# A change to a kernel

A Trainium2 kernel in Tile for eight cores. Each change is traced through the code before it is run; then its result is given, and at the end why.

## The inputs

From the reference program:

~~~python
kernel_name = 'mk_conv_preact_d2_conv_nchw256_r2_dc9fe8'
~~~

The reference program's inputs, by name, type and shape, before any split over the cores:

~~~text
x: bfloat16 [2, 128, 128, 128]
L0_conv_Wa: bfloat16 [128, 128]
L0_conv_ba: bfloat16 [128]
L0_conv_Wb: bfloat16 [128, 128]
L0_conv_bb: bfloat16 [128]
L0_conv_Wg: bfloat16 [128, 128]
L0_conv_bg: bfloat16 [128]
L0_conv_Wo: bfloat16 [128, 128]
L0_conv_bo: bfloat16 [128]
L1_conv_w_off: bfloat16 [18, 128, 3, 3]
L1_conv_b_off: bfloat16 [18]
L1_conv_w_def: bfloat16 [128, 128, 3, 3]
~~~

## The kernel

This version passes the check below. Lines that stand in the diff are not repeated here, as marked.

~~~python
from concourse import bass, mybir
from concourse.masks import make_identity
BF = mybir.dt.bfloat16
F32 = mybir.dt.float32
ACT = mybir.ActivationFunctionType
ALU = mybir.AluOpType
H = 128
W = 128
# ... lines 9 to 23 stand in the diff
    nc = tc.nc
    x = ins["x"]
    out = outs[0]
    with (
        tc.sbuf_pool(name="const", bufs=1) as const,
        tc.sbuf_pool(name="keep", bufs=1) as keep,
        tc.psum_pool(name="psum", bufs=1) as psum,
    ):
        def ps_f(name):
# ... lines 33 to 288 stand in the diff
~~~

## The check

Each version is built for the chip and then run in the instruction-level simulator with its race detector on. The run must end, and the outputs must be finite and agree with the reference within bounds. A version can fail by a data race, a semaphore race, a deadlock, NaN or inf, wrong values, a read of memory that it has not written, or a refusal by the build. The simulator fills memory that was never written with NaN and refuses most reads of bytes that still belong to an earlier tile. Tile gives a tile its slot at its first write; tiles of one tag take their slots in the order in which the code first writes them, while other ready work may be reordered; a deadlock over slots is found when the kernel is built.

## Change 1, to the kernel above

~~~diff
--- before.py
+++ after.py
@@ -9,15 +9,17 @@
 C = 128
 CL = 16
 RQ = 32
-HALO = 3
-RS = RQ + 2 * HALO
-NST = 4
-RT = RS + NST
-ZW = 3 + 132 + 3
+RS = RQ + 6
+ZW = 138
 NBX = 22
+NB = 23
+GB = 4 * NB
+ZPB = 10 * NB + 2
 NCLS = 24
 WIN = 120
+MTS = 153
 RAD = 2
+EPS = 1e-5
 def input_shard_spec():
     return {"x": (None, ("core_a", "core_b", "hbm"), None, None)}
 def kernel(tc, ins, outs):
@@ -33,256 +35,400 @@
             return psum.tile([128, 512], F32, name=name, tag="f", bufs=5)
         def ps_t(name):
             return psum.tile([128, 1024], BF, name=name, tag="t", bufs=3)
-        ident = const.tile([128, 128], BF, name="ident")
-        make_identity(nc, ident[:])
         stage0 = tc.sbuf_pool(name="stage0", bufs=1)
         s0 = stage0.__enter__()
         xin = s0.tile([128, 2, CL, W], BF, name="xin")
-        qs = [nc.sync, nc.scalar]
         for g in range(4):
             for b in range(2):
-                qs[b].dma_start(
+                nc.sync.dma_start(
                     out=xin[:, b, 4 * g:4 * g + 4, :],
                     in_=x[b, 4 * g:4 * g + 4, :, :].rearrange("c h w -> h c w"),
                 )
         wts = const.tile([128, 4, 128], BF, name="wts")
-        for i, n in enumerate(["Wa", "Wb", "Wg", "Wo"]):
-            nc.gpsimd.dma_start(out=wts[:, i, :], in_=ins["L0_conv_" + n][:, :])
         bias = const.tile([128, 3], BF, name="bias")
+        bbc = const.tile([128, 128], BF, name="bbc")
+        boff = const.tile([1, 18], BF, name="boff")
+        w18 = s0.tile([18, C, 9], BF, name="w18")
+        wdn = s0.tile([128, C, 9], BF, name="wdn")
+        for i, n in enumerate(["Wa", "Wg", "Wb"]):
+            nc.scalar.dma_start(out=wts[:, i, :], in_=ins["L0_conv_" + n][:, :])
         for i, n in enumerate(["ba", "bg", "bo"]):
-            nc.gpsimd.dma_start(out=bias[:, i:i + 1], in_=ins["L0_conv_" + n][:].unsqueeze(1))
-        bbc = const.tile([128, 128], BF, name="bbc")
-        nc.gpsimd.dma_start(out=bbc[:], in_=ins["L0_conv_bb"][:].partition_broadcast(128))
-        wl = tc.sbuf_pool(name="wl", bufs=1)
-        wlp = wl.__enter__()
-        w18 = wlp.tile([18, C, 9], BF, name="w18")
-        nc.gpsimd.dma_start(out=w18[:], in_=ins["L1_conv_w_off"][:, :, :, :].rearrange("j c a b -> j c (a b)"))
-        wdn = wlp.tile([128, C, 9], BF, name="wdn")
-        nc.gpsimd.dma_start(out=wdn[:], in_=ins["L1_conv_w_def"][:, :, :, :].rearrange("o c a b -> o c (a b)"))
-        boff = const.tile([1, 18], BF, name="boff")
-        nc.gpsimd.dma_start(out=boff[:], in_=ins["L1_conv_b_off"][:].unsqueeze(0))
-        z = keep.tile([128, RS, ZW], BF, name="z")
-        nc.gpsimd.memset(z[:], 0.0)
-        x1c = keep.tile([128, RQ, W], BF, name="x1c")
-        osb = keep.tile([128, RQ, W], BF, name="osb")
-        mts = [keep.tile([88, 24, 146], BF, name="mt%d" % i) for i in range(3)]
-        for t in mts:
-            nc.gpsimd.memset(t[:], 0.0)
+            nc.scalar.dma_start(out=bias[:, i:i + 1], in_=ins["L0_conv_" + n][:].unsqueeze(1))
+        nc.scalar.dma_start(out=bbc[:], in_=ins["L0_conv_bb"][:].partition_broadcast(128))
+        nc.scalar.dma_start(out=wts[:, 3, :], in_=ins["L0_conv_Wo"][:, :])
+        nc.sync.dma_start(out=w18[:], in_=ins["L1_conv_w_off"][:, :, :, :].rearrange("j c a b -> j c (a b)"))
+        nc.sync.dma_start(out=boff[:], in_=ins["L1_conv_b_off"][:].unsqueeze(0))
+        nc.sync.dma_start(out=wdn[:], in_=ins["L1_conv_w_def"][:, :, :, :].rearrange("o c a b -> o c (a b)"))
+        ident = const.tile([128, 128], BF, name="ident")
+        make_identity(nc, ident[:])
         ones = const.tile([128, 128], F32, name="ones")
         nc.vector.memset(ones[:], 1.0 / 128.0)
+        warm = const.tile([128, 1], BF, name="warm")
+        nc.vector.memset(warm[:], 0.0)
+        nc.scalar.activation(warm[:], warm[:], ACT.Sigmoid)
+        mts = [keep.tile([GB, NCLS * MTS], BF, name="mt%d" % i) for i in range(2)]
+        for t in mts:
+            nc.vector.memset(t[:], 0.0)
         e0 = const.tile([128, 128], BF, name="e0")
         nc.vector.memset(e0[:], 0.0)
         nc.vector.memset(e0[0:1, :], 1.0)
-        brow = const.tile([128, NCLS, 18], BF, name="brow")
-        nc.vector.memset(brow[:], 0.0)
-        nc.vector.tensor_copy(brow[0:1, :, :], boff[:].unsqueeze(1).to_broadcast([1, NCLS, 18]))
+        z = keep.tile([128, 40, ZW], BF, name="z")
+        zp = keep.tile([128, 24, ZPB], BF, name="zp")
+        x1c = keep.tile([128, RQ, W], BF, name="x1c")
+        osb = keep.tile([128, RQ, W], BF, name="osb")
+        x1t = s0.tile([128, 3 + 2 * H + 3, CL], BF, name="x1t")
         dcol = const.tile([128, 5], F32, name="dcol")
+        mhalf = const.tile([128, 8], F32, name="mhalf")
+        nc.gpsimd.memset(mhalf[:], -0.5)
         for d in range(5):
             nc.gpsimd.memset(dcol[:, d:d + 1], float(RAD - d))
-        mhalf = const.tile([128, 8], F32, name="mhalf")
-        nc.gpsimd.memset(mhalf[:], -0.5)
-        woff = const.tile([128, 9, 18], BF, name="woff")
-        pt = ps_t("pw")
-        for k in range(9):
-            nc.tensor.transpose(pt[:, k * 18:(k + 1) * 18], w18[:, :, 8 - k], ident[0:18, 0:18])
-        nc.vector.tensor_copy(woff[:].rearrange("c k j -> c (k j)"), pt[:, 0:162])
-        wd = const.tile([128, 9, 128], BF, name="wd")
-        for h in range(2):
-            pt = ps_t("pw")
-            n = 5 if h == 0 else 4
-            for k in range(n):
-                nc.tensor.transpose(pt[:, k * 128:(k + 1) * 128], wdn[:, :, h * 5 + k], ident[:])
-            nc.vector.tensor_copy(wd[:, h * 5:h * 5 + n, :].rearrange("c k o -> c (k o)"), pt[:, 0:n * 128])
-        x1t = s0.tile([128, 2, CL, 3 + H + 3], BF, name="x1t")
-        nc.gpsimd.memset(x1t[:, :, :, 0:3], -1.0e30)
-        nc.gpsimd.memset(x1t[:, :, :, 131:134], -1.0e30)
-        send = s0.tile([128, 8, RT, CL], BF, name="send")
-        recv = s0.tile([128, 8, RT, CL], BF, name="recv")
-        stat2 = keep.tile([128, 8, 2], F32, name="stat2")
+        nc.gpsimd.memset(x1t[:, 0:3, :], 0.0)
+        nc.gpsimd.memset(x1t[:, 259:262, :], 0.0)
+        recv = s0.tile([128, 8, RS * CL], BF, name="recv")
+        NSR = 8
+        ssend = s0.tile([128, 8, NSR, CL], BF, name="ssend")
+        srecv = s0.tile([128, 8, NSR * CL], BF, name="srecv")
+        stat1 = const.tile([128, 8, 2], F32, name="stat1")
+        stat2 = const.tile([128, 8, 2], F32, name="stat2")
+        sc1 = const.tile([128, 2, 8], F32, name="sc1")
+        sc2 = const.tile([128, 2, 8], F32, name="sc2")
         with tc.sbuf_pool(name="l0", bufs=2) as l0:
-            def combine(mv, n, eps):
-                st = l0.tile([128, n, 2], F32, name="st%d" % n)
-                nc.vector.tensor_copy(st[:, :, 0:1], mv[:, :, 0:1])
-                nc.vector.tensor_tensor(st[:, :, 1:2], mv[:, :, 0:1], mv[:, :, 0:1], op=ALU.mult)
-                nc.vector.tensor_tensor(st[:, :, 1:2], st[:, :, 1:2], mv[:, :, 1:2], op=ALU.add)
+            def combine(mv, u0, n, sc, negmean):
+                me, va = mv[:, u0:u0 + n, 0], mv[:, u0:u0 + n, 1]
+                sq = l0.tile([128, 8], F32, name="sq")
+                nc.vector.tensor_tensor(sq[:, 0:n], me, me, op=ALU.mult)
+                nc.vector.tensor_tensor(va, sq[:, 0:n], va, op=ALU.add)
                 ps = ps_f("pst")
-                nc.tensor.matmul(ps[:, 0:2 * n], lhsT=ones[:], rhs=st[:].rearrange("p n s -> p (n s)"), start=True, stop=True)
-                gm = l0.tile([128, n, 2], F32, name="gm%d" % n)
-                nc.vector.tensor_copy(gm[:].rearrange("p n s -> p (n s)"), ps[:, 0:2 * n])
-                sc = l0.tile([128, n, 3], F32, name="sc%d" % n)
-                nc.vector.tensor_tensor(sc[:, :, 2:3], gm[:, :, 0:1], gm[:, :, 0:1], op=ALU.mult)
-                nc.vector.tensor_tensor(sc[:, :, 2:3], gm[:, :, 1:2], sc[:, :, 2:3], op=ALU.subtract)
-                nc.vector.tensor_scalar(sc[:, :, 2:3], sc[:, :, 2:3], 0.0, eps, op0=ALU.max, op1=ALU.add)
-                nc.gpsimd.tensor_tensor(sc[:, :, 0], sc[:, :, 2], mhalf[:, 0:n], op=ALU.pow)
-                nc.vector.scalar_tensor_tensor(sc[:, :, 1:2], gm[:, :, 0:1], -1.0, sc[:, :, 0:1], op0=ALU.mult, op1=ALU.mult)
-                return sc
-            for g in range(4):
-                mv = l0.tile([128, 2, 2], F32, name="mv")
+                nc.tensor.matmul(ps[:, 0:2 * n], lhsT=ones[:], rhs=mv[:, u0:u0 + n, :].rearrange("p n s -> p (n s)"), start=True, stop=True)
+                gm = l0.tile([128, 16], F32, name="gm")
+                nc.vector.tensor_copy(gm[:, 0:2 * n], ps[:, 0:2 * n])
+                gv = gm[:, 0:2 * n].rearrange("p (n s) -> p n s", s=2)
+                nc.vector.scalar_tensor_tensor(sq[:, 0:n], gv[:, :, 0], -1.0, gv[:, :, 0], op0=ALU.mult, op1=ALU.mult)
+                nc.vector.scalar_tensor_tensor(sq[:, 0:n], sq[:, 0:n], EPS, gv[:, :, 1], op0=ALU.add, op1=ALU.add)
+                nc.vector.tensor_scalar(sq[:, 0:n], sq[:, 0:n], EPS, None, op0=ALU.max)
+                nc.gpsimd.tensor_tensor(sc[:, 0, u0:u0 + n], sq[:, 0:n], mhalf[:, 0:n], op=ALU.pow)
+                if negmean:
+                    nc.vector.tensor_scalar(sc[:, 1, u0:u0 + n], gv[:, :, 0], -1.0, None, op0=ALU.mult)
+                else:
+                    nc.vector.scalar_tensor_tensor(
+                        sc[:, 1, u0:u0 + n], gv[:, :, 0], -1.0, sc[:, 0, u0:u0 + n], op0=ALU.mult, op1=ALU.mult)
+            def xu(u):
+                return xin[:, u % 2, 4 * (u // 2):4 * (u // 2) + 4, :]
+            def stats1(u):
+                bs = l0.tile([128, 6], F32, name="bs")
+                nc.vector.bn_stats(bs[:], xu(u).rearrange("p c w -> p (c w)"))
+                nc.vector.bn_aggr(stat1[:, u, :], bs[:])
+            live = {}
+            def stage_a(u):
+                ptr = ps_t("ptr")
+                for j in range(4):
+                    nc.tensor.transpose(ptr[:, j * 128:(j + 1) * 128], xu(u)[:, j, :], ident[:])
+                pT = l0.tile([128, 512], BF, name="pT")
+                nc.vector.tensor_scalar(pT[:], ptr[:, 0:512], sc1[:, 0, u:u + 1], sc1[:, 1, u:u + 1], op0=ALU.mult, op1=ALU.add)
+                live[u] = [pT]
+            def stage_b(u):
+                pT, = live[u]
+                pa = ps_f("pa")
+                nc.tensor.matmul(pa[:], lhsT=wts[:, 0, :], rhs=pT[:], start=True, stop=True)
+                pb = ps_f("pb")
+                for j in range(4):
+                    nc.tensor.matmul(pb[:, j * 128:(j + 1) * 128], lhsT=pT[:, j * 128:(j + 1) * 128], rhs=wts[:, 2, :], start=True, stop=True)
+                pg = ps_f("pg")
+                nc.tensor.matmul(pg[:], lhsT=wts[:, 1, :], rhs=pT[:], start=True, stop=True)
+                aT = l0.tile([128, 512], BF, name="aT")
+                nc.scalar.activation(aT[:], pa[:], ACT.Identity, bias=bias[:, 0:1])
+                bm = l0.tile([128, 4, 128], BF, name="bm")
+                pbv = pb[:].rearrange("p (c l) -> p c l", c=4)
+                if u % 2:
+                    nc.scalar.activation(bm[:], pbv, ACT.Copy)
+                else:
+                    nc.vector.tensor_copy(bm[:], pbv)
+                gT = l0.tile([128, 512], BF, name="gT")
+                nc.scalar.activation(gT[:], pg[:], ACT.Sigmoid, bias=bias[:, 1:2])
+                live[u] = [aT, bm, gT]
+            def stage_c(u):
+                aT, bm, gT = live[u]
+                pab = ps_f("pab")
+                nc.tensor.matmul(pab[:], lhsT=bbc[:], rhs=aT[:], start=True, stop=False)
+                for j in range(4):
+                    nc.tensor.matmul(pab[:, j * 128:(j + 1) * 128], lhsT=bm[:, j, :], rhs=aT[:, j * 128:(j + 1) * 128], start=False, stop=(j == 3))
+                m = l0.tile([128, 512], BF, name="m")
+                nc.vector.tensor_tensor(m[:], pab[:], gT[:], op=ALU.mult)
+                live[u] = [m]
+            def stage_d(u):
+                m, = live.pop(u)
+                b, g = u % 2, u // 2
+                po = ps_f("po")
+                nc.tensor.matmul(po[:], lhsT=wts[:, 3, :], rhs=m[:], start=True, stop=False)
+                for j in range(4):
+                    nc.tensor.matmul(po[:, j * 128:(j + 1) * 128], lhsT=xu(u)[:, j, :], rhs=ident[:], start=False, stop=(j == 3))
+                nc.scalar.activation(
+                    x1t[:, 3 + 128 * b:131 + 128 * b, 4 * g:4 * g + 4].rearrange("p h c -> p c h"),
+                    po[:].rearrange("p (c h) -> p c h", c=4), ACT.Identity, bias=bias[:, 2:3])
+                bs2 = l0.tile([128, 6], F32, name="bs2")
+                nc.vector.bn_stats(bs2[:], po[:])
+                nc.vector.bn_aggr(stat2[:, u, :], bs2[:])
+                nc.vector.tensor_tensor(stat2[:, u, 0:1], stat2[:, u, 0:1], bias[:, 2:3], op=ALU.add)
+            for t in range(11):
+                if t == 0:
+                    stats1(0)
+                    stats1(1)
+                    combine(stat1, 0, 2, sc1, False)
+                if t == 1:
+                    for u in range(2, 8):
+                        stats1(u)
+                    combine(stat1, 2, 6, sc1, False)
+                if t >= 2 and t - 2 < 8:
+                    stage_c(t - 2)
+                if t < 8:
+                    stage_a(t)
+                if t >= 1 and t - 1 < 8:
+                    stage_b(t - 1)
+                if t >= 3:
+                    stage_d(t - 3)
+                if t == 8:
+                    combine(stat2, 0, 6, sc2, True)
+            with tc.collective(replica_groups=[list(range(8))], shared_outs=[recv[:], srecv[:]], sems=2) as cc:
+                xs = x1t[:, 0:38, :]
+                src = bass.AP(tensor=xs.tensor, offset=xs.offset, ap=[list(xs.ap[0]), [32 * CL, 8], [1, RS * CL]])
+                inc0 = cc.remote_dma_broadcast_einops(recv[:], src, remote_sem=cc.sems[0], rearrange="R p S f -> S p R f")
+                combine(stat2, 6, 2, sc2, True)
+                nc.gpsimd.memset(ssend[:], 0.0)
                 for b in range(2):
-                    bs = l0.tile([128, 6], F32, name="bs")
-                    nc.vector.bn_stats(bs[:], xin[:, b, 4 * g:4 * g + 4, :].rearrange("p c w -> p (c w)"))
-                    nc.vector.bn_aggr(mv[:, b, :], bs[:])
-                sc = combine(mv, 2, 1e-5)
-                for b in range(2):
-                    ptr = ps_t("ptr")
-                    for j in range(4):
-                        nc.tensor.transpose(ptr[:, j * 128:(j + 1) * 128], xin[:, b, 4 * g + j, :], ident[:])
-                    pT = l0.tile([128, 512], BF, name="pT")
-                    nc.vector.tensor_scalar(pT[:], ptr[:, 0:512], sc[:, b, 0:1], sc[:, b, 1:2], op0=ALU.mult, op1=ALU.add)
-                    pa = ps_f("pa")
-                    nc.tensor.matmul(pa[:], lhsT=wts[:, 0, :], rhs=pT[:], start=True, stop=True)
-                    pb = ps_f("pb")
-                    for j in range(4):
-                        nc.tensor.matmul(pb[:, j * 128:(j + 1) * 128], lhsT=pT[:, j * 128:(j + 1) * 128], rhs=wts[:, 1, :], start=True, stop=True)
-                    pg = ps_f("pg")
-                    nc.tensor.matmul(pg[:], lhsT=wts[:, 2, :], rhs=pT[:], start=True, stop=True)
-                    aT = l0.tile([128, 512], BF, name="aT")
-                    nc.scalar.activation(aT[:], pa[:], ACT.Identity, bias=bias[:, 0:1])
-                    bm = l0.tile([128, 4, 128], BF, name="bm")
-                    nc.vector.tensor_tensor(bm[:], pb[:].rearrange("p (c l) -> p c l", c=4), bbc[:].unsqueeze(1).to_broadcast([128, 4, 128]), op=ALU.add)
-                    gT = l0.tile([128, 512], BF, name="gT")
-                    nc.scalar.activation(gT[:], pg[:], ACT.Sigmoid, bias=bias[:, 1:2])
-                    pab = ps_f("pab")
-                    for j in range(4):
-                        nc.tensor.matmul(pab[:, j * 128:(j + 1) * 128], lhsT=bm[:, j, :], rhs=aT[:, j * 128:(j + 1) * 128], start=True, stop=True)
-                    m = l0.tile([128, 512], BF, name="m")
-                    nc.vector.tensor_tensor(m[:], pab[:], gT[:], op=ALU.mult)
-                    po = ps_f("po")
-                    nc.tensor.matmul(po[:], lhsT=wts[:, 3, :], rhs=m[:], start=True, stop=False)
-                    for j in range(4):
-                        nc.tensor.matmul(po[:, j * 128:(j + 1) * 128], lhsT=xin[:, b, 4 * g + j, :], rhs=ident[:], start=False, stop=(j == 3))
-                    nc.scalar.activation(
-                        x1t[:, b, 4 * g:4 * g + 4, 3:131], po[:].rearrange("p (c h) -> p c h", c=4), ACT.Identity, bias=bias[:, 2:3]
-                    )
-                    bs2 = l0.tile([128, 6], F32, name="bs2")
-                    xs = l0.tile([128, 512], BF, name="xs")
-                    nc.vector.tensor_copy(xs[:].rearrange("p (c h) -> p c h", c=4), x1t[:, b, 4 * g:4 * g + 4, 3:131])
-                    nc.vector.bn_stats(bs2[:], xs[:])
-                    nc.vector.bn_aggr(stat2[:, b * 4 + g, :], bs2[:])
-                    for q in range(4):
-                        nc.gpsimd.tensor_copy(
-                            send[:, b * 4 + q, 0:RS, 4 * g:4 * g + 4],
-                            x1t[:, b, 4 * g:4 * g + 4, 32 * q:32 * q + RS].rearrange("p c h -> p h c"),
-                        )
-            sc2 = combine(stat2, 8, 1e-5)
-            for s in range(2):
-                full = l0.tile([128, 2, 4, 4], F32, name="full")
-                hi = l0.tile([128, 2, 4, 4], BF, name="hi")
-                lo = l0.tile([128, 2, 4, 4], BF, name="lo")
-                nc.vector.tensor_copy(
-                    full[:].rearrange("p b g j -> p (b g) j"), sc2[:, :, s:s + 1].to_broadcast([128, 8, 4]))
-                nc.vector.tensor_copy(hi[:], full[:])
-                nc.vector.tensor_tensor(lo[:], full[:], hi[:], op=ALU.subtract)
-                for b in range(2):
-                    for r, t in ((RS + 2 * s, hi), (RS + 2 * s + 1, lo)):
-                        nc.vector.tensor_copy(
-                            send[:, b * 4:b * 4 + 4, r, :],
-                            t[:, b, :, :].rearrange("p g j -> p (g j)").unsqueeze(1).to_broadcast([128, 4, 16]),
-                        )
-        with tc.collective(replica_groups=[list(range(8))], shared_outs=[recv[:]], sems=1) as cc:
-            inc = cc.remote_dma_broadcast_einops(
-                recv[:].rearrange("p r h c -> p r (h c)"), send[:].rearrange("p r h c -> p r (h c)"),
-                remote_sem=cc.sems[0], rearrange="R p S f -> S p R f")
-            cc.wait_inc(cc.sems[0], inc, acquire=[recv[:]])
-        rowt = s0.tile([128, RT, C], BF, name="rowt")
-        for h0, h1 in ((RS, RT), (0, 8), (8, 16), (16, 24), (24, 32), (32, RS)):
+                    nc.gpsimd.memset(ssend[:, 4 * b, 4, :], -1.0e30)
+                    nc.gpsimd.memset(ssend[:, 4 * b + 3, 6, :], -1.0e30)
+                for s in range(2):
+                    full = sc2[:, s, :].rearrange("p (g b) -> p b g", b=2)
+                    hi = l0.tile([128, 2, 4], BF, name="hi")
+                    lo = l0.tile([128, 2, 4], BF, name="lo")
+                    nc.vector.tensor_copy(hi[:], full)
+                    nc.vector.tensor_tensor(lo[:], full, hi[:], op=ALU.subtract)
+                    for i, t in enumerate((hi, lo)):
+                        for b in range(2):
+                            tv = t[:, b, :].unsqueeze(1).unsqueeze(3)
+                            for row, q0, q1 in (((i, 0, 4),) if s == 0 else ((2 + i, 0, 4), (4 + i, 1, 4), (6 + i, 0, 3))):
+                                n = q1 - q0
+                                nc.vector.tensor_copy(
+                                    ssend[:, 4 * b + q0:4 * b + q1, row, :].rearrange("p q (g j) -> p q g j", j=4),
+                                    tv.to_broadcast([128, n, 4, 4]))
+                inc1 = cc.remote_dma_broadcast_einops(
+                    srecv[:], ssend[:].rearrange("p r h c -> p r (h c)"), remote_sem=cc.sems[1], rearrange="R p S f -> S p R f")
+                woff0 = l0.tile([128, 9, 18], BF, name="woff0", bufs=1)
+                pt = ps_t("pw")
+                for k in range(9):
+                    nc.tensor.transpose(pt[:, k * 18:(k + 1) * 18], w18[:, :, 8 - k], ident[0:18, 0:18])
+                nc.vector.tensor_copy(woff0[:].rearrange("c k j -> c (k j)"), pt[:, 0:162])
+                wd0 = l0.tile([128, 9, 128], BF, name="wd0", bufs=1)
+                for h in range(2):
+                    pt = ps_t("pw")
+                    n = 5 if h == 0 else 4
+                    for k in range(n):
+                        nc.tensor.transpose(pt[:, k * 128:(k + 1) * 128], wdn[:, :, h * 5 + k], ident[:])
+                    nc.vector.tensor_copy(wd0[:, h * 5:h * 5 + n, :].rearrange("c k o -> c (k o)"), pt[:, 0:n * 128])
+                brow = const.tile([128, NCLS, 18], BF, name="brow")
+                nc.gpsimd.memset(brow[:], 0.0)
+                nc.gpsimd.tensor_copy(brow[0:1, :, :], boff[:].unsqueeze(1).to_broadcast([1, NCLS, 18]))
+                nc.gpsimd.memset(z[:, :, 0:3], 0.0)
+                nc.gpsimd.memset(z[:, :, 131:ZW], 0.0)
+                nc.gpsimd.memset(z[:, RS:40, 3:131], 0.0)
+                nc.gpsimd.memset(zp[:, :, 9 * NB:ZPB], 0.0)
+                cc.wait_inc(cc.sems[0], inc0, acquire=[recv[:]])
+                cc.wait_inc(cc.sems[1], inc1, acquire=[srecv[:]])
+            rowt = s0.tile([128, RS, C], BF, name="rowt")
+            rv = recv[:].rearrange("p s (h c) -> p h s c", c=CL)
+            groups = [(0, 8), (8, 16), (16, 24), (24, 32), (32, RS)]
+            for h0, h1 in groups:
+                nc.vector.tensor_copy(rowt[:, h0:h1, :].rearrange("p h (s c) -> p h s c", s=8), rv[:, h0:h1, :, :])
+            srow = s0.tile([128, NSR, C], BF, name="srow")
             nc.vector.tensor_copy(
-                rowt[:, h0:h1, :].rearrange("p h (s c) -> p h s c", s=8), recv[:, :, h0:h1, :].rearrange("p s h c -> p h s c"))
-        rows = rowt[:]
-        pst = ps_f("pst2")
-        for s in range(2):
-            for t in range(2):
-                nc.tensor.matmul(pst[:, s:s + 1], lhsT=rows[:, RS + 2 * s + t, :], rhs=e0[:, 0:1], start=(t == 0), stop=(t == 1))
-        cst = const.tile([128, 2], F32, name="cst")
-        nc.vector.tensor_copy(cst[:], pst[:, 0:2])
-        for r0 in range(0, RS, 8):
-            n = min(8, RS - r0)
-            ptr = ps_t("pz")
-            for r in range(n):
-                nc.tensor.transpose(ptr[:, r * 128:(r + 1) * 128], rows[:, r0 + r, :], ident[:])
-            pv = ptr[:, 0:n * 128].rearrange("p (r w) -> p r w", r=n)
-            nc.scalar.activation(z[:, r0:r0 + n, 3:131], pv, ACT.Relu, scale=cst[:, 0:1], bias=cst[:, 1:2])
-            a, bnd = max(r0, 3), min(r0 + n, 35)
-            nc.vector.tensor_copy(x1c[:, a - 3:bnd - 3, :], pv[:, a - r0:bnd - r0, :])
-        wl.__exit__(None, None, None)
+                srow[:].rearrange("p h (s c) -> p h s c", s=8), srecv[:].rearrange("p s (h c) -> p h s c", c=CL))
+            pst = ps_f("pst2")
+            for s in range(4):
+                for t in range(2):
+                    nc.tensor.matmul(pst[:, s:s + 1], lhsT=srow[:, 2 * s + t, :], rhs=e0[:, 0:1], start=(t == 0), stop=(t == 1))
+            cst = const.tile([128, 4], F32, name="cst")
+            nc.vector.tensor_copy(cst[:], pst[:, 0:4])
+            woff = const.tile([128, 9, 18], BF, name="woff")
+            nc.vector.tensor_scalar(woff[:], woff0[:], cst[:, 0:1], None, op0=ALU.mult)
+            wd = const.tile([128, 9, 128], BF, name="wd")
+            nc.vector.tensor_scalar(wd[:], wd0[:], cst[:, 0:1], None, op0=ALU.mult)
+            for gi, (r0, r1) in enumerate(groups):
+                n = r1 - r0
+                ptr = ps_t("pz")
+                for r in range(n):
+                    nc.tensor.transpose(ptr[:, r * 128:(r + 1) * 128], rowt[:, r0 + r, :], ident[:])
+                pv = ptr[:, 0:n * 128].rearrange("p (r w) -> p r w", r=n)
+                for a, e, col in ((r0, min(r1, 3), 2), (max(r0, 3), min(r1, 35), 1), (max(r0, 35), r1, 3)):
+                    if a >= e:
+                        continue
+                    dst, src = z[:, a:e, 3:131], pv[:, a - r0:e - r0, :]
+                    if gi % 2:
+                        nc.scalar.activation(dst, src, ACT.Relu, bias=cst[:, col:col + 1])
+                    else:
+                        nc.vector.tensor_scalar(dst, src, cst[:, col:col + 1], 0.0, op0=ALU.add, op1=ALU.max)
+                a, e = max(r0, 3), min(r1, 35)
+                if gi % 2:
+                    nc.vector.tensor_copy(x1c[:, a - 3:e - 3, :], pv[:, a - r0:e - r0, :])
+                else:
+                    nc.scalar.activation(x1c[:, a - 3:e - 3, :], pv[:, a - r0:e - r0, :], ACT.Copy)
         stage0.__exit__(None, None, None)
         with tc.sbuf_pool(name="l1", bufs=2) as l1:
-            msb = [l1.tile([WIN, 216, 88], BF, name="msb%d" % i, bufs=1) for i in range(2)]
-            zw = l1.tile([128, 176, WIN], BF, name="zw", bufs=1)
-            for by in range(8):
-                src0 = z[:, 4 * by:4 * by + 10, 0:12]
-                sap = [list(d) for d in src0.ap]
-                src = bass.AP(tensor=src0.tensor, offset=src0.offset, ap=[sap[0], [6, NBX], [ZW, 10], [1, 12]])
-                nc.vector.tensor_copy(zw[:, by * NBX:(by + 1) * NBX, :].rearrange("p b (s t) -> p b s t", s=10), src)
-            for G in range(2):
+            msb = [l1.tile([WIN, 216, GB], BF, name="msb%d" % i, bufs=1) for i in range(2)]
+            zt = z[:, 0:1, 0:1]
+            def zview(row, ap):
+                return bass.AP(tensor=zt.tensor, offset=zt.offset + row, ap=[list(zt.ap[0])] + ap)
+            def phase_copy(G):
+                for i, yph in enumerate((2, 3, 0, 1)):
+                    if G == 0:
+                        b0, b1 = (0, 5) if yph >= 2 else (1, 5)
+                    else:
+                        b0, b1 = 5, 9
+                    n = b1 - b0
+                    dst = zp[:, yph * 6:yph * 6 + 6, b0 * NB:b1 * NB].rearrange("p x (y j) -> p x y j", j=NB)
+                    src = zview((4 * b0 + yph) * ZW, [[1, 6], [4 * ZW, n], [6, NB]])
+                    if G == 0:
+                        if i % 2:
+                            nc.vector.tensor_copy(dst, src)
+                        else:
+                            nc.scalar.activation(dst, src, ACT.Copy)
+                    else:
+                        nc.gpsimd.tensor_copy(dst, src)
+            hats = [None, None]
+            def offsets(G):
                 po = ps_f("poff")
-                nc.tensor.matmul(po[0:88, 0:432], lhsT=e0[:, 0:88], rhs=brow[:].rearrange("p c j -> p (c j)"), start=True, stop=False)
-                pv = po[0:88, 0:432].rearrange("p (y x j) -> p y x j", y=4, x=6)
+                nc.tensor.matmul(po[0:GB, 0:432], lhsT=e0[:, 0:GB], rhs=brow[:].rearrange("p c j -> p (c j)"), start=True, stop=False)
+                pv = po[0:GB, 0:432].rearrange("p (y x j) -> p y x j", y=4, x=6)
                 for ry in range(-1, 5):
                     for rx in range(-1, 7):
                         y0, y1 = max(ry - 1, 0), min(ry + 1, 3) + 1
                         x0, x1 = max(rx - 1, 0), min(rx + 1, 5) + 1
                         wv = woff[:].rearrange("c (a b) j -> c a b j", a=3)[:, y0 - ry + 1:y1 - ry + 1, x0 - rx + 1:x1 - rx + 1, :]
-                        lhs = zw[:, 88 * G:88 * G + 88, (HALO + ry) * 12 + HALO + rx]
+                        sy, sx = 3 + ry, 3 + rx
+                        st = (4 * G + sy // 4) * NB + sx // 6
+                        lhs = zp[:, (sy % 4) * 6 + sx % 6, st:st + GB]
                         nc.tensor.matmul(pv[:, y0:y1, x0:x1, :], lhsT=lhs, rhs=wv, start=False, stop=(ry == 4 and rx == 6))
-                tt = l1.tile([88, 5, 432], F32, name="tt", tag="S")
+                tt = l1.tile([GB, 5, 432], F32, name="tt", bufs=1)
+                hat = l1.tile([GB, 5, NCLS, 9, 2], BF, name="hat")
+                hv = hat[:].rearrange("p d c k a -> p d (c k a)")
                 for d in range(5):
-                    nc.scalar.activation(tt[:, d, :], po[0:88, 0:432], ACT.Abs, bias=dcol[0:88, d:d + 1])
-                hat = l1.tile([88, 5, 24, 9, 2], BF, name="hat", bufs=1)
-                nc.vector.tensor_scalar(hat[:].rearrange("p d c k a -> p (d c k a)"), tt[:].rearrange("p d n -> p (d n)"), 1.0, -1.0, op0=ALU.min, op1=ALU.add)
+                    nc.scalar.activation(tt[:, d, :], po[0:GB, 0:432], ACT.Abs, bias=dcol[0:GB, d:d + 1])
+                    nc.vector.tensor_scalar(hv[:, d, :], tt[:, d, :], 1.0, -1.0, op0=ALU.min, op1=ALU.add)
+                hats[G] = hat
+            def products(G, k, eng):
+                hat = hats[G]
+                mt = mts[k % 2]
+                hv = hat[:, :, :, k, :].rearrange("p d c a -> p c d a")
+                hy = hv[:, :, :, 0:1].to_broadcast([GB, NCLS, 5, 5])
+                hx = hv[:, :, :, 1].unsqueeze(2).to_broadcast([GB, NCLS, 5, 5])
+                d0 = mt[:, 26:27]
+                o = bass.AP(tensor=d0.tensor, offset=d0.offset, ap=[list(d0.ap[0]), [MTS, NCLS], [12, 5], [1, 5]])
+                eng.tensor_tensor(o, hy, hx, op=ALU.mult)
+            def mt_group(G, k, h, eng):
+                ky, kx = k // 3, k % 3
+                off = (2 - ky) * 12 + 2 - kx
+                mt = mts[k % 2]
+                ptr = ps_t("pm")
+                for i in range(8):
+                    c = 8 * h + i
+                    st = 26 + c * MTS - ((c // 6 + 2) * 12 + c % 6 + 2) + off
+                    nc.tensor.transpose(ptr[0:WIN, i * GB:(i + 1) * GB], mt[:, st:st + WIN], ident[0:GB, 0:GB])
+                c0 = k * NCLS + 8 * h
+                dst, src = msb[G][:, c0:c0 + 8, :].rearrange("p c b -> p (c b)"), ptr[0:WIN, 0:8 * GB]
+                if eng == "a":
+                    nc.scalar.activation(dst, src, ACT.Copy)
+                else:
+                    nc.vector.tensor_copy(dst, src)
+            zws, xws = {}, {}
+            def window(by, eng):
+                zw = l1.tile([128, NBX, WIN], BF, name="zw")
+                eng.tensor_copy(zw[:].rearrange("p b (s t) -> p b s t", s=10),
+                                zview(4 * by * ZW, [[6, NBX], [ZW, 10], [1, 12]]))
+                zws[by] = zw
+                xws[by] = l1.tile([WIN, NBX, 128], BF, name="xw")
+            def xw_group(by, b0, eng):
+                n = min(8, NBX - b0)
+                ptr = ps_t("px")
+                for i in range(n):
+                    nc.tensor.transpose(ptr[0:WIN, i * 128:(i + 1) * 128], zws[by][:, b0 + i, :], ident[:])
+                dst, src = xws[by][:, b0:b0 + n, :].rearrange("p b c -> p (b c)"), ptr[0:WIN, 0:n * 128]
+                if eng == "a":
+                    nc.scalar.activation(dst, src, ACT.Copy)
+                else:
+                    nc.vector.tensor_copy(dst, src)
+            Ss = {}
+            def samp(by, bx, eng):
+                G, byl = by // 4, by % 4
+                if bx == 0:
+                    Ss[by] = l1.tile([128, 36, 132], BF, name="S")
+                sp = ps_f("sp")
+                for i in range(2):
+                    nc.tensor.matmul(sp[:, i * 216:(i + 1) * 216], lhsT=xws[by][:, bx + i, :],
+                                     rhs=msb[G][:, :, byl * NB + bx + i], start=True, stop=True)
+                src = sp[:, 0:432].rearrange("p (i m x) -> p m i x", i=2, x=6)
+                dst = Ss[by][:, :, 6 * bx:6 * bx + 12].rearrange("p m (i x) -> p m i x", i=2)
+                if eng == "a":
+                    nc.scalar.activation(dst, src, ACT.Copy)
+                else:
+                    nc.vector.tensor_copy(dst, src)
+            def wdef(by):
+                pw = ps_f("pwd")
                 for k in range(9):
-                    ky, kx = k // 3, k % 3
-                    mt = mts[k % 3]
-                    for y in range(4):
-                        hv = hat[:, :, 6 * y:6 * y + 6, k, :].rearrange("p d x a -> p x d a")
-                        hy = hv[:, :, :, 0:1].to_broadcast([88, 6, 5, 5])
-                        hx = hv[:, :, :, 1].unsqueeze(2).to_broadcast([88, 6, 5, 5])
-                        p0 = (y + 2) * 12 + 2
-                        dst = mt[:, 6 * y, p0:p0 + 1]
-                        o = bass.AP(tensor=dst.tensor, offset=dst.offset, ap=[list(dst.ap[0]), [147, 6], [12, 5], [1, 5]])
-                        nc.vector.tensor_tensor(o, hy, hx, op=ALU.mult)
-                    off = (2 - ky) * 12 + 2 - kx
+                    nc.tensor.matmul(pw[:], lhsT=wd[:, k, :], rhs=Ss[by][:, 4 * k:4 * k + 4, 0:128], start=(k == 0), stop=(k == 8))
+                nc.vector.tensor_tensor(
+                    osb[:, 4 * by:4 * by + 4, :], pw[:].rearrange("p (y x) -> p y x", y=4), x1c[:, 4 * by:4 * by + 4, :], op=ALU.add)
+            stg = [tc.dram_tile([8, 128, 4 * W], BF, name="stg%d" % i) for i in range(8)]
+            with tc.collective(replica_groups=[list(range(8))], shared_outs=[s[:, :, :] for s in stg], sems=8) as cc:
+                incs = {}
+                def send(by):
+                    incs[by] = cc.remote_dma_broadcast_einops(
+                        stg[by][:, :, :], osb[:, 4 * by:4 * by + 4, :].rearrange("p r w -> p (r w)"),
+                        remote_sem=cc.sems[by], repeat="R p f -> S R p f")
+                def store(by):
+                    cc.wait_inc(cc.sems[by], incs[by], acquire=[stg[by][:, :, :]])
+                    for b in range(2):
+                        [nc.sync, nc.sync][b].dma_start(
+                            out=out[b, :, :, :].rearrange("o (q r) w -> q o r w", q=4)[:, :, 4 * by:4 * by + 4, :].rearrange("q o r w -> q o (r w)"),
+                            in_=stg[by][4 * b:4 * b + 4, :, :])
+                phase_copy(0)
+                window(0, nc.vector)
+                offsets(0)
+                phase_copy(1)
+                window(1, nc.vector)
+                for by in range(2):
+                    for j, b0 in enumerate((0, 8, 16)):
+                        xw_group(by, b0, "a" if j % 2 else "v")
+                offsets(1)
+                for k in range(9):
+                    products(0, k, nc.gpsimd if k % 3 == 2 else nc.vector)
                     for h in range(3):
-                        ptr = ps_t("pm")
-                        for i in range(8):
-                            nc.tensor.transpose(ptr[0:WIN, i * 88:(i + 1) * 88], mt[:, 8 * h + i, off:off + WIN], ident[0:88, 0:88])
-                        c0 = k * 24 + 8 * h
-                        nc.vector.tensor_copy(msb[G][:, c0:c0 + 8, :].rearrange("p c b -> p (c b)"), ptr[0:WIN, 0:704])
-                for byl in range(4):
-                    by = 4 * G + byl
-                    S = l1.tile([128, 36, 132], BF, name="S", tag="S")
-                    xw = l1.tile([WIN, NBX, 128], BF, name="xw")
-                    for b0 in range(0, NBX, 8):
-                        n = min(8, NBX - b0)
-                        ptr = ps_t("px")
-                        for i in range(n):
-                            bx = b0 + i
-                            nc.tensor.transpose(ptr[0:WIN, i * 128:(i + 1) * 128], zw[:, by * NBX + bx, :], ident[:])
-                        nc.scalar.activation(xw[:, b0:b0 + n, :].rearrange("p b c -> p (b c)"), ptr[0:WIN, 0:n * 128], ACT.Copy)
-                    for bx in range(0, NBX, 2):
-                        sp = ps_f("sp")
-                        for i in range(2):
-                            bi = byl * NBX + bx + i
-                            nc.tensor.matmul(sp[:, i * 216:(i + 1) * 216], lhsT=xw[:, bx + i, :], rhs=msb[G][:, :, bi], start=True, stop=True)
-                        for i in range(2):
-                            src = sp[:, i * 216:(i + 1) * 216].rearrange("p (m x) -> p m x", x=6)
-                            dst = S[:, :, 6 * (bx + i):6 * (bx + i) + 6]
-                            if i == 0:
-                                nc.scalar.activation(dst, src, ACT.Copy)
-                            else:
-                                nc.vector.tensor_copy(dst, src)
-                    pw = ps_f("pwd")
-                    for k in range(9):
-                        nc.tensor.matmul(pw[:], lhsT=wd[:, k, :], rhs=S[:, 4 * k:4 * k + 4, 0:128], start=(k == 0), stop=(k == 8))
-                    nc.vector.tensor_tensor(
-                        osb[:, 4 * by:4 * by + 4, :], pw[:].rearrange("p (y x) -> p y x", y=4), x1c[:, 4 * by:4 * by + 4, :], op=ALU.add)
-        with tc.sbuf_pool(name="gat", bufs=1) as gat:
-            every = gat.tile([128, 8, RQ * W], BF, name="every")
-            with tc.collective(replica_groups=[list(range(8))], shared_outs=[every[:]], sems=1) as cc:
-                inc = cc.remote_dma_broadcast_einops(
-                    every[:], osb[:].rearrange("p r w -> p (r w)"), remote_sem=cc.sems[0], repeat="R p f -> S p R f")
-                cc.wait_inc(cc.sems[0], inc, acquire=[every[:]])
-            for b in range(2):
-                qs[b].dma_start(
-                    out=out[b, :, :, :].rearrange("c h w -> c (h w)"),
-                    in_=every[:, 4 * b:4 * b + 4, :].rearrange("p q f -> p (q f)"))
+                        mt_group(0, k, h, "a" if h == 2 else "v")
+                fill = []
+                for by in range(8):
+                    if by < 4:
+                        for k in ([0, 1, 2], [3, 4], [5, 6], [7, 8])[by]:
+                            fill += [lambda k=k: products(1, k, nc.gpsimd)]
+                            fill += [lambda k=k, h=h: mt_group(1, k, h, "v") for h in range(3)]
+                    nfill = len(fill)
+                    fill += []
+                    if by + 2 < 8:
+                        window_at, xg = by + 2, [(by + 2, b0) for b0 in (0, 8, 16)]
+                    else:
+                        xg = []
+                    n = NBX // 2
+                    done = 0
+                    for i in range(n):
+                        samp(by, 2 * i, "a" if by < 4 or i % 2 == 0 else "v")
+                        want = (i + 1) * nfill // n
+                        while done < want:
+                            fill[done]()
+                            done += 1
+                    fill = []
+                    wdef(by)
+                    send(by)
+                    if xg:
+                        window(by + 2, nc.vector)
+                        for j, (a, b0) in enumerate(xg):
+                            xw_group(a, b0, "v")
+                    if by >= 1:
+                        store(by - 1)
+                store(7)
~~~

### Trace

1. What the diff alters, in order.
- Constants: `NB = 23`, `GB = 92`, `ZPB = 232`, `MTS = 153`, `RS = 38`, `ZW = 138`.
- Loads move to sync and scalar; the weight order becomes Wa, Wg, Wb, Wo.
- `mts` becomes two flat tiles [92, 3672]; `z` has 40 rows; `zp` [128, 24, 232] is new in `keep`.
- `x1t` becomes row-major; `send` is replaced by an overlapping source AP, and statistics travel in `ssend`/`srecv` on a second semaphore.
- Layer 0 becomes stages a to d over eight units, PSUM tags "f" (5) and "t" (3) unchanged.
- `cst` grows to four columns, and its scale folds into `woff` and `wd`.
- Layer 1: `phase_copy` fills `zp`, `offsets` reads it; windows, products, transposes and samples interleave; output goes through eight DRAM tiles `stg` with eight semaphores.

2. Stage pipeline slots. At t=2 the order is `stage_c(0)`, `stage_a(2)`, `stage_b(1)`. `pT` of unit 2 takes the slot of unit 0, whose readers were in `stage_b(0)` at t=1. `stage_c(0)` has read `aT`, `bm`, `gT` of unit 0 before `stage_b(1)` writes another slot. `m` lives one trip. At t=10 only `stage_d(7)` remains. Two buffers suffice.

3. Normalisation order. `combine(stat1, 0, 2, ...)` precedes `stage_a(0)`, and units 2 to 7 are combined at t=1, before `stage_a(2)`. `combine(stat2, 0, 6, ...)` follows `stage_d(5)` at t=8, and units 6 and 7 are combined after t=10. The variance is `-mean*mean + EPS + E2`, clamped at EPS, matching the old form.

4. Does the bias matmul use the accumulation flags safely? `bbc` with `start=True` writes all 512 columns of one bank; the four following use `start=False` on written columns. The Trainium skill's PSUM page says such a matmul adds where the bit is set, so each adds. The product is sum over k of (pb[k,l] + bb[l])·aT[k,n], as before.

5. Exchange. The shard step is `32 * CL`, the length `RS * CL`. Shard 7 starts at row 224 and ends at 262, exactly the rows of `x1t`. Rows 0–2 and 259–261 are zeroed. Halo rows at the batch seam carry the other batch, but columns 2 and 3 of `cst` become -1e30 for q=0 and q=3, and the max with 0 gives zero. The scale moved into the weights is positive, so relu commutes with it.

6. Is every byte of `z` written? Rows 0–37, columns 3–130 come from the groups; columns 0–2 and 131–137 and rows 38–39 from memsets. `window(7)` reads rows 28–37, columns up to 6·21+11 = 137. Closed.

7. `mts` indexing. `st` for c=0, k=8 is 26−26+0 = 0; for c=23, k=0 it is 26+3519−67+26 = 3504, ending at 3624 of 3672. Relative to a class base the window spans −67 to +119 at the widest; the previous class ends at −101 and the next begins at +153. Only one class is in each window. Position inside it is (y+ky)·12+x+kx, maximum 119. Correct.

8. `zp` writes. For G=0 the slice is `b0 * NB:b1 * NB` with `b1 = 5`: blocks 0–4 (yph 2, 3) or 1–4 (yph 0, 1), thus columns up to 114. For G=1, blocks 5–8: columns 115–206. The memset `zp[:, :, 9 * NB:ZPB]` covers 207–231.

9. `zp` reads: `st = (4 * G + sy // 4) * NB + sx // 6`, slice `st:st + GB`. First trip G=0, ry=−1, rx=−1: sy=2, sx=2, st=0, columns 0–91: written. With rx=4, sx=7: st=1, columns 1–92: written. For ry=1, rx=−1: sy=4, st=23, columns 23–114: written, to the last byte. For ry=1, rx=3: sy=4, sx=6, st=24, columns 24–115. Column 115 is block 5, j=0, which `phase_copy(0)` did not write. For G=1 the same case gives st=116, columns 116–207; 207 is covered by the memset.

10. Could something else have written column 115 before? The calls run `phase_copy(0)`, `window(0, ...)`, `offsets(0)`, `phase_copy(1)`. Only `phase_copy(1)` writes column 115, on gpsimd, and it comes later in the code. Its write overlaps the bytes `offsets(0)` reads, so Tile makes it wait as write-after-read. Nothing allows it earlier. `zp` sits in `keep` with its own `bufs=1` slot, and the prior writes to it are only the memset and `phase_copy(0)`. The 128-partition bytes at column 115 are therefore unwritten when the stationary operand is loaded, on every schedule.

11. Does it matter that partition 91 is padding (byl=3, j=22)? Samples use `byl * NB + bx + i` up to 69+21 = 90, so the column is discarded later. But the matmul loads it as stationary column 91, the sum at partition 91 becomes NaN, and ACT reads `po[0:GB, 0:432]` including that row. The NaN then continues into `tt`. Discarding it later does not prevent the read itself. The j+1 spill for rows 0 to 2 lands in the next block's first element, which is finite.

12. Remaining places. SBUF in layer 1: `msb` 79488, `tt` 8640, `hat` 8640, `zw` 10560, `xw` 11264, `S` 19008, `keep` 53248, `const` about 6 KB: near 197 KB of about 212,800 bytes. The pm transposes fill 8·92 = 736 of 1024 columns. `xw` and `S` rotate on two slots; `window(by + 2, ...)` comes after block `by` has finished its samples. gpsimd handles only SBUF operands. Each `store` waits on its own `cc.sems[by]`.

13. Weighing. The exchange, pipeline and `mts` arithmetic hold. The one certain fault is in `offsets(0)`: `lhs` with st=24 reads `zp` column 115, whose only writer is `phase_copy(1)`, later. The forecast is a failure as a read of never-written memory, visible as NaN at partition 91 of the offsets bank; a pass would need the simulator to tolerate that padding lane.

Verdict before the run: it reads memory that it has not written, or goes out of bounds (chance of passing: 17 in 100).

### Result

The version read memory that it had not written, or went out of bounds.

~~~text
concourse.bass_interp.WorkerFailure: Worker process crashed during simulation: 1 (exit code 1), 2 (exit code 1), 3 (exit code 1), 4 (exit code 1), 5 (exit code 1), 6 (exit code 1), 7 (exit code 1), 8 (exit code 1)
Worker 1 raised RuntimeError: Attempt to read data for sbuf tensor zp_150 (id: 20) accessed memory that's partially uninitialized
(The other workers' errors are in this exception's `raised`, and on stderr.)
~~~

## Trying a fix

Step 9 found it: the partially uninitialized read of `zp_150` is the stationary load in `offsets(0)` reaching column 115, block 5, before `phase_copy(1)` writes it. Block 5 must be filled by `phase_copy(0)`, so the boundary between its two branches moves from 5 to 6.

~~~diff
--- before.py
+++ after.py
@@ -281,7 +281,7 @@
                 for i, yph in enumerate((2, 3, 0, 1)):
                     if G == 0:
-                        b0, b1 = (0, 5) if yph >= 2 else (1, 5)
+                        b0, b1 = (0, 6) if yph >= 2 else (1, 6)
                     else:
-                        b0, b1 = 5, 9
+                        b0, b1 = 6, 9
                     n = b1 - b0
                     dst = zp[:, yph * 6:yph * 6 + 6, b0 * NB:b1 * NB].rearrange("p x (y j) -> p x y j", j=NB)
~~~

The first copies now reach column 137, past the 115 that `offsets(0)` needs; the second fill 138 to 206 and the memset 207 to 231. Source rows end at 23 and 35, inside `z`. No tile grows, and padding partition 91 receives finite values. The run stopped early in layer 1, so a fault in the samples, the `stg` exchange or the values may still be hidden; their indices recount correctly, which favours a pass. Chance of passing: 84 in 100.

The patched version passed the check.

The run confirms that filling block 5 before `offsets(0)` removes the refused read; the patched version was not run on a chip. This cures the fault: every slice, padding lane included, now reads written bytes. Four blocks, one per `yph`, move from the gpsimd copies of `phase_copy(1)` to vector and scalar, ahead of `offsets(0)`. The two changed lines are halves of one boundary move, and no other printed place needs it.

## Why change 1 failed

The deciding rule is that a matmul's operand may read only bytes already written, padding included; it comes from the stated check and from the message. Before the change, the loop over `by` filled all 176 positions of `zw` ahead of the loop over `G`, and the slices of 88 carried no padding lane.

On a chip (not run), the unwritten column would hold leftover bytes and affect only lane 91 of the offsets. That lane then enters the `mt` transposes as a contracted row. Finite leftovers do no harm; whether a leftover NaN would spread there was not tested.

The trace in hindsight. Steps 9 and 10 decided it, and both hold. Recounted false steps:

Step 7: "(y+ky)·12+x+kx, maximum 119" is at most 67 as written; 119 needs the hat shifts as well, up to 4 in each direction: 9·12+11. Its conclusion stands.

Step 13: "visible as NaN at partition 91 of the offsets bank" is not what occurred: the read itself was refused, so no NaN formed. Step 11's NaN chain is likewise not run.

The patched version leaves the exchange and stage lines and the `mts` index arithmetic as they were, so its pass settles those doubts for the simulator. No step rested on left-out lines.

To carry over. When a buffer is filled in two parts and a reader takes shifted slices padded to a whole block, compute the last column at the largest shift and check that the part already filled covers it, even for lanes whose results are discarded.
